# A change to a kernel

A Trainium2 kernel in raw Bass. Each change is traced through the code before it is run; then its result is given, and at the end why.

## The inputs

From the reference program:

~~~python
kernel_name = 'mk_recurrent_d1_jaxref_r8_2f67fb'
~~~

The reference program's inputs, by name, type and shape:

~~~text
L0_attn_x: float32 [4, 512, 128]
L0_attn_W_dkv: float32 [128, 32]
L0_attn_W_uk: float32 [32, 512]
L0_attn_W_uv: float32 [32, 512]
L0_attn_W_dq: float32 [128, 64]
L0_attn_W_uq: float32 [64, 512]
L0_attn_W_qr: float32 [64, 256]
L0_attn_W_kr: float32 [128, 32]
L0_attn_W_out: float32 [512, 128]
L0_attn_idx_wq: float32 [128, 256]
L0_attn_idx_wk: float32 [128, 64]
L0_attn_idx_w: float32 [4]
L0_attn_raw_delta: float32 [16]
L0_ffn_wqkv: float32 [2, 128, 1536]
L0_ffn_q_scale: float32 [2, 64]
L0_ffn_k_scale: float32 [2, 64]
L0_ffn_wo: float32 [2, 512, 128]
L0_ffn_ln_g: float32 [2, 128]
L0_ffn_ln_b: float32 [2, 128]
L0_ffn_w1: float32 [2, 128, 682]
L0_ffn_b1: float32 [2, 682]
L0_ffn_w2: float32 [2, 341, 128]
L0_ffn_b2: float32 [2, 128]
~~~

## The kernel

This version passes the check below. Parts that the changes do not touch are left out, as marked.

~~~python
from contextlib import ExitStack
import numpy as np
import concourse.bass as bass
from concourse import mybir
B, L, D = 4, 512, 128
P = 128
TILES = L // P
WIN = 64
NW_T = P // WIN
CKV, CQ, ROPE, HALF = 32, 64, 32, 16
HEADS, DH = 8, 64
IDX_HEADS = 4
TOPK = 96
FAR = TOPK - WIN
LAYERS = 2
INNER = HEADS * DH
HID = 341
HCH = [(0, 128), (128, 128), (256, HID - 256)]
PAIRS = HEADS // 2
SLOTS = 2 * WIN
# ... lines 21 to 24 left out
class Columns:
    def __init__(self):
        self.at, self.n = {}, 0
    def add(self, name, width):
        self.at[name] = (self.n, self.n + width)
        self.n += width
def layout():
# ... lines 32 to 42 stand in the diff
        r.add(name, width)
    w = Columns()
    for name, width in (("dq", CQ), ("dkv4", 128), ("kr4", 128), ("kr4p", 128), ("idxq", IDX_HEADS * DH),
                        ("idxk2", 128), ("qr", 256), ("qrp", 256), ("qkv", LAYERS * 3 * INNER),
                        ("wo", LAYERS * 4 * D), ("w1", LAYERS * 2 * HID),
                        ("w2", LAYERS * 3 * D), ("qks", LAYERS * 4), ("lng", LAYERS), ("lnb", LAYERS),
                        ("b1a", LAYERS * 3), ("b1g", LAYERS * 3), ("b2", LAYERS), ("idxw", IDX_HEADS),
                        ("delta", 1)):
        w.add(name, width)
    s = Columns()
    for name, width in (("uqT", HEADS * CQ), ("ukT", HEADS * CKV), ("uvT", HEADS * CKV), ("out", HEADS * D)):
        s.add(name, width)
    return c, r, w, s
def constants():
    c, r, _, _ = layout()
    a, rot = np.zeros((P, c.n), np.float32), np.zeros((P, r.n), np.float32)
    def put(name, v):
        to, at = (a, c.at) if name in c.at else (rot, r.at)
# ... lines 61 to 68 left out
    half = np.arange(0, DH, 2, dtype=np.float32)
# ... lines 70 to 81 left out
    sgn = np.where(p % ROPE < HALF, -1.0, 1.0)
# ... lines 83 to 91 left out
    first = (p < WIN)[:, None]
# ... lines 93 to 116 left out
class Region:
    def __init__(self, full):
        self.full, self.jobs, self.read = full, {}, []
    def start(self, pe, b, job, read, count, also=None):
        assert (b, job) not in self.jobs, (b, job)
        self.jobs[b, job] = len(self.jobs) + 1
        for done in self.read:
            pe.wait_ge(*done)
        self.read = [read(b, count)] + ([also] if also else [])
    def more(self, b, job):
        self.jobs[b, job] = len(self.jobs) + 1
    def nth(self, b, job):
        return self.jobs[b, job]
class Signal:
    def __init__(self, sem, a_pass):
        self.sem, self.a_pass = sem, a_pass
    def __call__(self, b, count):
        return self.sem, b * self.a_pass + count
class Signals:
    def __init__(self, make):
        def sem(name, a_pass):
            return Signal(make(name), a_pass)
# ... lines 139 to 205 left out
        self.x_loaded = sem("x_loaded", 16)
# ... lines 207 to 220 left out
        self.oT_ready = sem("oT_ready", 4)
        self.fT_ready = sem("fT_ready", 4)
        self.out_ready = sem("out_ready", 4)
        self.next_stats = sem("next_stats", 1)
# ... lines 225 to 230 stand in the diff
class Core:
    pass
def spin(nc, k, bank, count):
    for _ in range(count):
        nc.tensor.matmul(bank, k.spin_w, k.spin_x, start=True, stop=True)
def stage(nc, b, k):
    F, BF, FH, U32 = mybir.dt.float32, mybir.dt.bfloat16, mybir.dt.float16, mybir.dt.uint32
    ALU, ACT, AX = mybir.AluOpType, mybir.ActivationFunctionType, mybir.AxisListType
    a, C, W = k.sems, k.C, k.W
    def far_width(i):
        return WIN + P * i
    nb = b + 1
    far_at = [sum(far_width(j) for j in range(i)) for i in range(TILES + 1)]
    QTR = FAR // RB
    COLS = SLOTS + P
# ... lines 246 to 248 left out
    rS, rG, rX, rY, rZ, rW, rU = k.rS, k.rG, k.rX, k.rY, k.rZ, k.rW, k.rU
    QUERIES, IDX, HOT, KEYS, LATE = 0, 4096, 5120, 9216, 15360
# ... lines 251 to 260 left out
    V, PT, SC = carve(LATE, 2, 8, P), carve(LATE + 4 * L, 2, 4, NW_T, COLS), carve(LATE + 12 * L, 2, 4, NW_T, COLS)
    hTb, sqb, lnb, hnb, x2b = (late[:, n, :] for n in range(5))
# ... lines 263 to 271 left out
    relu, pT, S = carve(LATE, 2, 2, far_at[TILES]), carve(LATE + 8 * L, 2, HEADS, P), carve(LATE + 12 * L, TILES, HEADS, SLOTS)
# ... lines 273 to 275 left out
    hT, x1, x2, mags, nmax, rsum, rrec = k.hT, k.x1, k.x2, k.mags, k.nmax, k.rsum, k.rrec
    def pair(n):
        return (k.X, rX) if n % 2 == 0 else (k.Y, rY)
    def half(par):
# ... lines 280 to 291 left out
        c, which = group(n)
# ... lines 293 to 314 left out
    with nc.Block() as block:
        @block.tensor
        def _(pe):
            mm = nc.tensor.matmul
# ... lines 319 to 344 left out
            def last_up(j):
                off, n = HCH[j]
                at = last_layer * 2 * HID + off
# ... lines 348 to 373 left out
            def local_scores(i):
                rS.start(pe, b, f"s{i}", a.jprob_ready, i + 1)
                if i == 0:
                    pe.wait_ge(*a.soft_ready(b, 2))
                    pe.wait_ge(*a.hid_ready(b, 3 * LAYERS))
                    pe.wait_ge(*a.content_kept(b, 2))
                    pe.wait_ge(*a.qb_ready(b, 2))
                at = 0 if i == 0 else COLS // 2
# ... lines 382 to 426 left out
            def weigh(i):
# ... lines 428 to 434 left out
                for w in range(NW_T):
                    for u in range(4):
                        for q in range(4):
                            at = w * P + 32 * u
                            last = mm(k.Wb[quarter(q), at:at + 32], V[:, i % 2, 4 * w + u, quarter(q)],
                                      PT[:, i % 2, q, w, SLOTS + 32 * u:SLOTS + 32 * u + 32], start=False, stop=True,
                                      skip_group_check=True)
                last.then_inc(rW.full, 1)
            def project_out(i):
# ... lines 444 to 447 left out
                last.then_inc(rU.full, 1)
            def turn_back(i):
                rW.start(pe, b, f"fin{i}", a.out_ready, i + 1)
                pe.wait_ge(*a.fT_ready(b, i + 1))
                nc.tensor.transpose(k.Wb[:, 0:P], fT[:, :], C("ident")).then_inc(rW.full, 1)
            def turn_input():
# ... lines 454 to 458 left out
                for i in range(TILES):
                    last = nc.tensor.transpose(k.Z[:, 0, tile(i)], k.xn[:, i, :], C("ident"))
                last.then_inc(rZ.full, 1)
            def keys_read():
                if b >= 0:
                    pe.wait_ge(*a.jprob_ready(b, TILES))
# ... lines 465 to 476 stand in the diff
                if i == 0 and hp == 0:
                    pe.wait_ge(*a.ki_ready(nb, 1))
                    pe.wait_ge(*a.qi_ready(nb, 1))
                reg, r = pair(hp)
                r.start(pe, nb, f"idx{i}.{hp}", a.relu_ready, 2 * i + hp + 1)
                for j in range(2):
                    last = mm(reg[:, j, 0:far_width(i)], qiT[half(j), hp, tile(i)], kiT[half(j), 0:far_width(i)],
                              start=True, stop=True)
# ... lines 485 to 500 stand in the diff
                        at, to, width = i * P + WIN * w, 96 * i + 32 * w, (1 + w) * 32
                        last = mm(k.Wb[:, to:to + width], k.xnT[:, at:at + P], weight, start=True, stop=True)
                last.then_inc(rW.full, 1)
# ... lines 504 to 506 left out
            def qk(l, n):
                c, which = group(n)
                at = l * 3 * INNER + (1 - which) * INNER + c * 2 * P
                reg, r = pair(n)
                r.start(pe, nb, f"qk{l}.{n}", a.parts_ready, NQK * l + n + 1, a.sq_ready(nb, 2 * (NQK * l + n + 1)))
                if n == 0:
# ... lines 513 to 520 stand in the diff
                                  start=True, stop=True, skip_group_check=True)
                last.then_inc(r.full, 1)
            def square_sums(l, g):
                rW.start(pe, nb, f"ss{l}.{g}", a.clip_ready, 2 * l + g + 1)
# ... lines 525 to 530 left out
                last.then_inc(rW.full, 1)
            def spread(l, g):
                rZ.start(pe, nb, f"rn{l}.{g}", a.normed, NQK * l + 2 * g + 2)
                pe.wait_ge(*a.rn_ready(nb, 2 * l + g + 1))
                for th in range(2):
                    for u in range(2):
                        last = mm(k.Z[:, u, by_time(th)], C("pick")[half(u), tile(th)], nrm[half(u), g, :],
                                  start=True, stop=True)
                last.then_inc(rZ.full, 1)
# ... lines 540 to 545 stand in the diff
                mm(k.Ub, hT[:, WIN + i * P:WIN + (i + 1) * P], W("qkv", l * 3 * INNER + 2 * INNER, INNER),
                   start=True, stop=True).then_inc(rU.full, 1)
            def scores(l, i, m):
                reg, r = pair(i)
                if m == 0:
                    r.start(pe, nb, f"s{l}.{i}", a.prob_ready, TILES * l + i + 1)
                    for par in range(2):
                        mm(reg[:, par, :].rearrange("p (c s) -> p c s", c=PAIRS), C("ident_bf").bitcast(BF),
# ... lines 554 to 577 left out
            def weigh_values(l, i):
# ... lines 579 to 587 left out
                last.then_inc(rW.full, 1)
            def project_heads(l, i):
# ... lines 590 to 594 left out
                pe.wait_ge(k.out_loaded, 32)
                for c in range(PAIRS):
                    last = mm(k.Ub[:, tile(i)], W("wo", (l * PAIRS + c) * D, D), oT[:, c, tile(i)],
                              start=(c == 0), stop=(c == PAIRS - 1))
                last.then_inc(rU.full, 1)
            def centre(l):
                rX.start(pe, nb, f"centred{l}", a.hn_ready, l + 1)
                shifted(2 * l + 2)
                mm(k.X[:, 0, :], C("centre"), hT[:, WIN:], start=True, stop=True).then_inc(rX.full, 1)
            def variance(l):
                rY.start(pe, nb, f"var{l}", a.lnh_ready, l + 1)
                pe.wait_ge(*a.sqh_ready(nb, l + 1))
                mm(k.Y[:, 0, :], C("mean_ones"), sq[:, 0, 0, :], start=True, stop=True).then_inc(rY.full, 1)
            def up(l, j):
                off, n = HCH[j]
# ... lines 610 to 615 stand in the diff
                r.more(nb, f"up{l}.{j} linear")
                mm(reg[0:n, 1, :], W("w1", l * 2 * HID + off, n), hn, start=True, stop=True).then_inc(r.full, 1)
            def down(l):
                rU.start(pe, nb, f"down{l}", a.x2_ready, l + 1)
                for j, (off, n) in enumerate(HCH):
# ... lines 621 to 626 stand in the diff
                rope_queries(0)
                last_centre()
                content_queries(0)
# ... lines 630 to 711 left out
            if nb < B:
# ... lines 713 to 718 left out
                values(0, 2)
                scores(0, 0, 0)
                scores(0, 0, 1)
# ... lines 722 to 727 stand in the diff
                scores(0, 3, 0)
                prob_T(0, 1)
                scores(0, 3, 1)
# ... lines 731 to 735 left out
                weigh_values(0, 2)
                prob_T(0, 3)
                project_heads(0, 1)
# ... lines 739 to 744 stand in the diff
                rope_keys()
                up(0, 0)
                up(0, 1)
# ... lines 748 to 793 left out
        def _(sp):
            def swap_queries():
                sp.wait_ge(*a.qa_ready(b, 2))
                for q in range(4):
                    for e in range(2):
                        lo, hi = 32 * q + 16 * e, 32 * q + 16 * (1 - e)
                        sp.dma_start(qs[lo:lo + 16, :, :], qa[hi:hi + 16, :, :]).then_inc(a.q_swapped.sem, 16)
            loads, stores = (a.idx_loaded0, a.idx_loaded1), (a.out_stored0, a.out_stored1)
            def load_idx(n):
                i, q = n // QTR, n % QTR
                sp.wait_ge(*a.onehot_ready(b, n - 1))
                sp.dma_start(idxb[:, n % 2, :].rearrange("p (r t) -> p r t", r=RB),
                             k.scratch[q * RB:(q + 1) * RB, tile(i)].partition_broadcast(P)).then_inc(loads[n % 2].sem, 16)
            def store(i):
                sp.wait_ge(*a.out_ready(b, i + 1))
                sp.dma_start(k.out_d[b:b + 1, i * P:(i + 1) * P, :].rearrange("a p d -> (a p) d"),
                             o_sb[:, i % 2, :]).then_inc(stores[i % 2].sem, 16)
            if b >= 0:
                for n, loaded in enumerate((a.idx_loaded0, a.idx_loaded1)):
                    sp.dma_start(idxb[:, n, :].rearrange("p (r t) -> p r t", r=RB),
                                 k.scratch[n * RB:(n + 1) * RB, 0:P].partition_broadcast(P)).then_inc(loaded.sem, 16)
# ... lines 815 to 819 left out
                if b < B - 1:
                    sp.wait_ge(*a.x2_ready(b, LAYERS))
                    sp.dma_start(k.x_next[:, :, :], k.x_d[b + 1:b + 2, :, :].rearrange("a (i p) d -> p (a i) d", p=P)
                                 ).then_inc(a.x_loaded.sem, 16)
# ... lines 824 to 837 left out
            if nb < B:
                for l in range(LAYERS):
                    for i in range(TILES):
                        sp.wait_ge(*a.v_ready(nb, TILES * l + i + 1))
                        sp.dma_start(v[half(1), 0, i, :], v[half(0), 1, i, :]).then_inc(a.v_shifted.sem, 16)
# ... lines 843 to 853 left out
        def _(pool):
            def join_norm(i, e):
                pool.wait_ge(*a.jrecip_ready(b, i + 1))
                part = SC[:, i % 2, 2 * e:2 * e + 2, :, :].rearrange("p q w s -> p (q w) s")
                scale = jrec[:, i % 2, 2 * e:2 * e + 2, :].rearrange("p q w -> p (q w)")
# ... lines 859 to 866 left out
            def sum_heads(i):
                n, at = far_width(i), slice(far_at[i], far_at[i + 1])
# ... lines 869 to 871 left out
                heads = relu[:, :, :, at].rearrange("p a nb n -> p (a nb) n")
# ... lines 873 to 880 left out
                nc.gpsimd.tensor_tensor(score[:, i % 2, c0:n], score[:, i % 2, c0:n], C("far_mask"), ALU.add).then_inc(a.score_ready.sem, 1)
# ... lines 882 to 888 left out
                nc.gpsimd.tensor_tensor(pprod[:, :, :], k.soft_kr[:, :, :], k.C2("tab_a", L), ALU.mult).then_inc(a.pool_prod.sem, 1)
# ... lines 890 to 937 left out
        def _(act):
# ... lines 939 to 960 left out
                op(lnb, k.Y[:, 1, :], ACT.Ln, bias=C("eps")).then_inc(a.lnh_ready.sem, 1)
# ... lines 962 to 964 left out
            def last_gelu(j):
                off, n = HCH[j]
# ... lines 967 to 1009 left out
            def copy_OT(i):
# ... lines 1011 to 1013 left out
                for q in range(4):
                    heads = k.Wb[quarter(q), 0:2 * P].rearrange("p (w t h) -> p h w t", w=NW_T, h=HEADS)
# ... lines 1016 to 1021 left out
                op(k.rstd[:, :], k.mv[:, :, 1], ACT.Ln, bias=C("eps")).then_inc(a.next_logvar.sem, 1)
# ... lines 1023 to 1063 left out
            def inverse_norms(l, g):
                act.wait_ge(*a.clip_ready(nb, 2 * l + g + 1))
                rows = nrm[:, g, :]
# ... lines 1067 to 1069 left out
            def exps(l, i):
# ... lines 1071 to 1074 left out
                for h in range(HEADS):
                    last = op(S[:, i, h, :], reg[:, h // 4, (h % 4) * P:(h % 4 + 1) * P], ACT.Exp,
                              bias=nmax[:, i, h:h + 1], accum_out=rsum[:, i, h:h + 1])
# ... lines 1078 to 1125 left out
                op(lnr, k.Y[:, 0, :], ACT.Ln, bias=C("eps")).then_inc(a.lnh_ready.sem, 1)
# ... lines 1127 to 1135 left out
                op(gl[0:n, j % 2, :], reg[0:n, 0, :], ACT.Gelu, bias=W("b1g", 3 * l + j, 1, rows=n)).then_inc(a.gelu_ready.sem, 1)
# ... lines 1137 to 1292 left out
        def _(dve):
            ve = nc.vector
            step = k.steps
            def link(ins):
                step[0] += 1
                ins.then_inc(a.dve_step, 1)
                dve.wait_ge(a.dve_step, step[0])
# ... lines 1300 to 1311 left out
                link(ve.tensor_tensor(per_head(prod), per_head(soft[:, c, :, :]), for_heads("tab_q"), ALU.mult))
# ... lines 1313 to 1319 left out
                link(ve.tensor_tensor(per_head(prodb), per_head(soft[:, c, :, :]), for_heads("tab_b"), ALU.mult))
# ... lines 1321 to 1326 left out
            def last_hidden(j):
                off, n = HCH[j]
                dve.wait_ge(rY.full, rY.nth(b, f"up{j} linear"))
                dve.wait_ge(*a.gelu_ready(b, 3 * last_layer + j + 1))
                ve.scalar_tensor_tensor(hidb[0:n, j, :], k.Y[0:n, 1, :], W("b1a", 3 * last_layer + j, 1, rows=n),
                                        glb[0:n, j % 2, :], ALU.add, ALU.mult).then_inc(a.hid_ready.sem, 1)
# ... lines 1333 to 1344 left out
                    last = ve.tensor_scalar(onehot[:, n % 2, j, :], idxb[:, n % 2, :], C("iota")[:, j:j + 1], None, ALU.is_equal)
# ... lines 1346 to 1363 left out
            def join_norm(i, e):
                dve.wait_ge(*a.jrecip_ready(b, i + 1))
                part = SC[:, i % 2, 2 * e:2 * e + 2, :, :].rearrange("p q w s -> p (q w) s")
                scale = jrec[:, i % 2, 2 * e:2 * e + 2, :].rearrange("p q w -> p (q w)")
# ... lines 1368 to 1378 left out
            def next_moments():
                dve.wait_ge(*a.x_loaded(b, 16))
                for i in range(TILES):
                    ins = ve.bn_stats(k.stats[:, i, :], k.x_next[:, i, :])
                ins.then_inc(a.next_stats.sem, 1)
                dve.wait_ge(*a.next_stats(b, 1))
                for i in range(TILES):
                    ins = ve.bn_aggr(k.mv[:, i, :], k.stats[:, i, :])
# ... lines 1387 to 1394 left out
            def sum_heads(i):
                n, at = far_width(i), slice(far_at[i], far_at[i + 1])
# ... lines 1397 to 1401 left out
                link(ve.tensor_tensor(out, out, C("far_mask")[:, P - n:], ALU.add))
# ... lines 1403 to 1411 left out
            def keep_indices(i):
                link(ve.tensor_copy(idx_f[:, :], idx_u[:, :]))
                if i == 0:
                    link(ve.tensor_tensor(idx_f[:, :], idx_f[:, :], C("keep0"), ALU.mult))
                    link(ve.tensor_tensor(idx_f[:, :], idx_f[:, :], C("fill0"), ALU.add))
                link(ve.transpose(idx_t[:, :], idx_f[:, :]))
                ins = ve.tensor_copy(k.idx_h[:, i, :], idx_t[:, :])
                if i < TILES - 1:
                    ins.then_inc(a.far_idx_kept.sem, 1)
                    dve.wait_ge(*a.far_idx_kept(nb, i + 1))
                else:
                    ins.then_inc(a.far_idx_ready.sem, 1)
            def shift_input():
                dve.wait_ge(*a.xnT_ready(nb, 1))
                ve.tensor_copy(hT[0:64, WIN:], k.xnT[0:64, WIN:]).then_inc(a.hT_lo_ready.sem, 1)
            def shift_x1(l):
                dve.wait_ge(*a.x1_ready(nb, l + 1))
                ve.tensor_copy(hT[0:64, WIN:], x1[0:64, 1:]).then_inc(a.hT_lo_ready.sem, 1)
            def shift_x2(l):
                dve.wait_ge(*a.x2_ready(nb, l + 1))
                ve.tensor_copy(hT[0:64, WIN:], x2[0:64, 1:]).then_inc(a.hT_lo_ready.sem, 1)
# ... lines 1433 to 1449 left out
            def clip(l, g):
                dve.wait_ge(rW.full, rW.nth(nb, f"ss{l}.{g}"))
                ve.tensor_scalar(nrm[:, g, :], k.Wb[:, 0:L // 2], 1.0e-24, None, ALU.max).then_inc(a.clip_ready.sem, 1)
            def normalise(l, n):
                dve.wait_ge(*a.ab_ready(nb, 2 * (NQK * l + n + 1)))
                dve.wait_ge(rZ.full, rZ.nth(nb, f"rn{l}.{n // 2}"))
                ve.tensor_tensor(rotated(n), rotated(n), k.Z[:, n % 2, :].unsqueeze(1).broadcast_to([P, 2, L]),
                                 ALU.mult).then_inc(a.normed.sem, 1)
# ... lines 1458 to 1465 left out
            def copy_o(l, i):
                dve.wait_ge(rW.full, rW.nth(nb, f"o{l}.{i}"))
                ve.tensor_copy(oT[:, :, tile(i)], k.Wb.rearrange("p (c t) -> p c t", c=PAIRS)).then_inc(a.o_ready.sem, 1)
            def keep_windows():
                dve.wait_ge(rW.full, rW.nth(nb, "ckvs"))
                rows = k.Wb[:, 0:TILES * 96].rearrange("p (i c) -> p i c", c=96)
                ve.tensor_copy(latents, rows[:, :, 32:96]).then_inc(a.latents_kept.sem, 1)
                ve.tensor_copy(k.ckvS.rearrange("p i w d -> p i (w d)"), rows[:, :, 0:64]).then_inc(a.ckvs_ready.sem, 1)
            def mu_softplus():
                dve.wait_ge(*a.mu_log(nb, 1))
                ve.scalar_tensor_tensor(latents[:, :, 32:64], latents[:, :, 32:64], 0.0, mags[:, :, :], ALU.max,
                                        ALU.add).then_inc(a.mu_soft.sem, 1)
            def value_rest():
                dve.wait_ge(*a.value_hi(nb, 1))
                ve.tensor_tensor(latents, latents, k.CX[:, :, 0, :], ALU.subtract).then_inc(a.value_rest.sem, 1)
            def value_lo():
                dve.wait_ge(*a.value_rest(nb, 1))
                dve.wait_ge(*a.value_mid(nb, 1))
                ve.tensor_tensor(k.CX[:, :, 2, :], latents, k.CX[:, :, 1, :], ALU.subtract).then_inc(a.value_lo.sem, 1)
            def rope_softplus():
# ... lines 1486 to 1491 stand in the diff
                if l == LAYERS - 1:
                    dve.wait_ge(*a.x_kept(nb, 1))
                    ve.tensor_tensor(k.x1b, k.Ub, x, ALU.add).then_inc(a.x1_ready.sem, 1)
                else:
                    ve.tensor_tensor(x1[:, 1:], k.Ub, x, ALU.add).then_inc(a.x1_ready.sem, 1)
            def norm_hidden(l):
                dve.wait_ge(*a.rstdh_ready(nb, l + 1))
                ve.tensor_tensor(hn, k.X[:, 0, :], rn, ALU.mult).then_inc(a.hn_ready.sem, 1)
            def hidden(l, j):
                off, n = HCH[j]
# ... lines 1502 to 1504 left out
                ve.scalar_tensor_tensor(hid[0:n, j, :], reg[0:n, 1, :], W("b1a", 3 * l + j, 1, rows=n),
                                        gl[0:n, j % 2, :], ALU.add, ALU.mult).then_inc(a.hid_ready.sem, 1)
            def add_hidden(l):
                dve.wait_ge(rU.full, rU.nth(nb, f"down{l}"))
                ve.scalar_tensor_tensor(x2[:, 1:], k.Ub, W("b2", l, 1), x1[:, 1:], ALU.add, ALU.add).then_inc(a.x2_ready.sem, 1)
# ... lines 1510 to 1593 left out
            if nb < B:
# ... lines 1595 to 1600 left out
                normalise(0, 0)
                normalise(0, 1)
                normalise(0, 2)
# ... lines 1604 to 1611 stand in the diff
                recips(0, 2)
                recips(0, 3)
                copy_o(0, 1)
                copy_o(0, 2)
# ... lines 1616 to 1621 stand in the diff
                hidden(0, 2)
                add_hidden(0)
                shift_x2(0)
# ... lines 1625 to 1677 left out
def build(nc, x_d, const_d, rot_d, weights_d, setup_d, scratch, q_scratch, out_d):
    F, BF, FH, U32 = mybir.dt.float32, mybir.dt.bfloat16, mybir.dt.float16, mybir.dt.uint32
    ALU, ACT, AX = mybir.AluOpType, mybir.ActivationFunctionType, mybir.AxisListType
    cc, rr, ww, ss = layout()
    top = ExitStack()
    with top:
        def sb(name, shape, dt=F, ctx=top):
            return ctx.enter_context(nc.sbuf_tensor(name, shape, dt))
        def sem(name):
            return top.enter_context(nc.semaphore(name))
        consts = sb("consts", [P, cc.n])
        wts = sb("wts", [P, ww.n])
        m1 = sb("m1", [CQ, HEADS * CKV])
        mo = sb("mo", [P, 2, D])
        rots = sb("rots", [P, rr.n])
        x_in, x_next = sb("x_in", [P, TILES, D]), sb("x_next", [P, TILES, D])
        xn = sb("xn", [P, TILES, D])
        stats, mv, rstd = sb("stats", [P, TILES, 6]), sb("mv", [P, TILES, 2]), sb("rstd", [P, TILES])
        xnT = sb("xnT", [P, WIN + L])
        soft_kr = sb("soft_kr", [P, 2, L])
        x1, x2 = sb("x1", [P, 1 + L]), sb("x2", [P, 1 + L])
        gate, qk_scale = sb("gate", [P, L]), sb("qk_scale", [P, 2 * LAYERS, 2])
        idx_h = sb("idx_h", [P, TILES, 32], FH)
        kc4, kb4 = sb("kc4", [P, WIN + L]), sb("kb4", [P, WIN + L])
        def C(name, rows=P):
            kept, at = (consts, cc.at) if name in cc.at else (rots, rr.at)
            return kept[0:rows, at[name][0]:at[name][1]]
        def C2(tab, width):
            s = cc.at[tab + "_c"][0]
            return consts[:, s:s + 2 * width].rearrange("p (a t) -> p a t", a=2)
        def trig(name):
            s = cc.at["cos_" + name][0]
            return consts[:, s:s + 2 * L].rearrange("p (a t) -> p a t", a=2)
        def W(name, lo=0, width=None, r0=0, rows=P):
            s = ww.at[name][0] + lo
            return wts[r0:r0 + rows, s:(ww.at[name][1] if width is None else s + width)]
# ... lines 1714 to 1828 stand in the diff
        k.qk_scale = qk_scale
        k.x_next, k.C2, k.trig, k.soft_kr = x_next, C2, trig, soft_kr
        k.heads_loaded, k.out_loaded = heads_loaded, out_loaded
        k.xn, k.stats, k.mv, k.rstd = xn, stats, mv, rstd
        k.spin_w = C("mean_ones").bitcast(BF)[:, 0:P]
        k.spin_x = consts[:, cc.at["mean_ones"][0]:cc.at["centre"][1]].bitcast(BF)
        k.x_in, k.xnT, k.gate, k.idx_h, k.m1, k.mo = x_in, xnT, gate, idx_h, m1, mo
        k.x_d, k.out_d, k.scratch = x_d, out_d, scratch
        k.sems, k.steps = signals, [0]
        k.rX, k.rY, k.rZ, k.rW, k.rU, k.rS = (Region(sem(f"{r}_full")) for r in ("x", "y", "z", "w", "u", "scores"))
        k.rG = tuple(Region(sem(f"gather{n}_full")) for n in range(2))
        k.x1b = x_next[:, :, :].rearrange("p i d -> p (i d)")
# ... lines 1841 to 1847 stand in the diff
        k.mags = sb("mags", [P, TILES, ROPE])
        k.nmax, k.rsum, k.rrec = (sb(n, [P, TILES, HEADS]) for n in ("nmax", "rsum", "rrec"))
        k.jmax, k.jbias, k.jsum, k.jrec = (sb(n, [P, 2, 4, NW_T]) for n in ("jmax", "jbias", "jsum", "jrec"))
        k.OT, k.fT, k.o_sb = sb("OT", [P, 2, P]), sb("fT", [P, P]), sb("o_sb", [P, 2, D])
        for b in range(-1, B):
            stage(nc, b, k)
def kernel(**inputs):
# ... lines 1855 to 1859 left out
    _, _, ww, ss = layout()
    consts, rots = constants()
    def rows(m, n=P):
# ... lines 1863 to 1871 left out
    qks = np.stack([np.concatenate([s, s]) for l in range(LAYERS)
# ... lines 1873 to 1889 left out
    weights = np.ascontiguousarray(np.concatenate([pieces[n] for n in ww.at], 1))
    def by_head(m, width):
        return m.reshape(m.shape[0], HEADS, width).transpose(2, 1, 0).reshape(width, -1)
    heads = {"uqT": by_head(g["W_uq"], DH), "ukT": by_head(g["W_uk"], DH), "uvT": by_head(g["W_uv"], DH),
# ... lines 1894 to 1906 left out
~~~

## The check

Each version is built for the chip and then run in the instruction-level simulator with its race detector on. The run must end, and the outputs must be finite and agree with the reference within bounds. A version can fail by a data race, a semaphore race, a deadlock, NaN or inf, wrong values, a read of memory that it has not written, or a refusal by the build. The simulator fills memory that was never written with NaN and refuses most reads of bytes that still belong to an earlier tile.

## Change 1, to the kernel above

~~~diff
--- before.py
+++ after.py
@@ -32,11 +32,10 @@
     c = Columns()
     for name, width in (("ident", P), ("half_ones", 32), ("pick", 2 * P), ("mean_ones", P), ("centre", P),
                         ("cos_q", L), ("sin_q", L), ("cos_k", L), ("sin_k", L),
+                        ("mask_f0", SLOTS // 2), ("mask_f", SLOTS // 2), ("ident_bf", P // 2), ("sgn", 1), ("eps", 1), ("negpi", 1),
                         ("tab_a_c", L), ("tab_a_s", L), ("tab_q_c", P), ("tab_q_s", P), ("tab_b_c", P), ("tab_b_s", P),
                         ("tab_r_c", FAR), ("tab_r_s", FAR),
-                        ("mask_f0", SLOTS // 2), ("mask_f", SLOTS // 2), ("ident_bf", P // 2), ("far_mask", P),
-                        ("keep0", FAR), ("fill0", FAR), ("iota", TILES), ("sgn", 1), ("eps", 1),
-                        ("negpi", 1)):
+                        ("far_mask", P), ("keep0", FAR), ("fill0", FAR), ("iota", TILES)):
         c.add(name, width)
     r = Columns()
     for name, width in (("sel", 2 * P), ("mask_a", 3 * P)):
@@ -225,6 +224,9 @@
         self.next_var = sem("next_var", 1)
         self.next_logvar = sem("next_logvar", 1)
         self.xn_ready = sem("xn_ready", 1)
+        self.products_kept = sem("products_kept", 1)
+        self.biases_kept = sem("biases_kept", 1)
+        self.hidden_folded = sem("hidden_folded", 1)
         self.next_rstd = sem("next_rstd", 1)
         self.out_stored0 = sem("out_stored0", 32)
         self.out_stored1 = sem("out_stored1", 32)
@@ -465,12 +467,14 @@
                     pe.wait_ge(*a.v_kept(b, NW_T * TILES))
             def index_queries():
                 pe.wait_ge(*a.xnT_ready(nb, 1))
+                pe.wait_ge(k.rest_loaded, 80)
                 rX.start(pe, nb, "qi", a.qi_ready, 1)
                 for c in range(2):
                     last = mm(k.X[:, c, :], W("idxq", c * P, P), k.xnT[:, WIN:], start=True, stop=True)
                 last.then_inc(rX.full, 1)
             def index_keys():
                 pe.wait_ge(*a.xnT_ready(nb, 1))
+                pe.wait_ge(k.rest_loaded, 80)
                 rY.start(pe, nb, "ki", a.ki_ready, 1)
                 mm(k.Y[:, 0, :], W("idxk2"), k.xnT[:, WIN:], start=True, stop=True).then_inc(rY.full, 1)
             def index_scores(i, hp):
@@ -485,16 +489,19 @@
                 last.then_inc(r.full, 1)
             def rope_keys():
                 pe.wait_ge(*a.xnT_ready(nb, 1))
+                pe.wait_ge(k.rest_loaded, 80)
                 rZ.start(pe, nb, "kr", a.kr_soft, 1)
                 mm(k.Z[:, 0, :], W("kr4"), k.xnT[:, WIN:], start=True, stop=True)
                 mm(k.Z[:, 1, :], W("kr4p"), k.xnT[:, WIN:], start=True, stop=True).then_inc(rZ.full, 1)
             def latent_pair():
                 pe.wait_ge(*a.xnT_ready(nb, 1))
+                pe.wait_ge(k.rest_loaded, 80)
                 rZ.start(pe, nb, "ckv", a.latent_keys, 1)
                 mm(k.Z[0:CQ, 1, :], W("dq"), k.xnT[:, WIN:], start=True, stop=True)
                 mm(k.Z[:, 0, :], W("dkv4"), k.xnT[:, WIN:], start=True, stop=True).then_inc(rZ.full, 1)
             def latent_windows():
                 pe.wait_ge(*a.xnT_ready(nb, 1))
+                pe.wait_ge(k.rest_loaded, 80)
                 rW.start(pe, nb, "ckvs", a.ckvs_ready, 1)
                 for i in range(TILES):
                     for w, weight in ((0, W("dkv4", 0, CKV)), (1, W("dkv4", 3 * CKV, CKV + ROPE))):
@@ -513,8 +520,7 @@
                     shifted(2 * l + 1)
                     if l == 0:
                         keys_read()
-                if l == 0:
-                    pe.wait_ge(k.heads_loaded, 16)
+                pe.wait_ge(k.heads_loaded[l], 16)
                 for e in range(2):
                     for j in range(4):
                         last = mm(reg[quarter(j), e, :], W("qkv", at + j * DH + 32 * e, 32), hT[:, WIN:],
@@ -540,6 +546,7 @@
             def values(l, i):
                 rU.start(pe, nb, f"v{l}.{i}", a.v_ready, TILES * l + i + 1)
                 if i == 0:
+                    pe.wait_ge(k.heads_loaded[l], 16)
                     shifted(2 * l + 1)
                     if l == 0:
                         keys_read()
@@ -610,6 +617,7 @@
                 reg, r = pair(j)
                 r.start(pe, nb, f"up{l}.{j}", a.hid_ready, 3 * l + j + 1)
                 if j == 0:
+                    pe.wait_ge(*a.hidden_folded(0, 1))
                     pe.wait_ge(*a.hn_ready(nb, l + 1))
                 mm(reg[0:n, 0, :], W("w1", l * 2 * HID + HID + off, n), hn,
                    start=True, stop=True).then_inc(r.full, 1)
@@ -621,6 +629,24 @@
                     pe.wait_ge(*a.hid_ready(nb, 3 * l + j + 1))
                     last = mm(k.Ub, W("w2", (l * 3 + j) * D, D, rows=n), hid[0:n, j, :], start=(j == 0), stop=(j == 2))
                 last.then_inc(rU.full, 1)
+            def head_products():
+                pe.wait_ge(k.rest_loaded, 80)
+                rU.start(pe, nb, "heads", a.products_kept, 1)
+                for h in range(HEADS):
+                    mm(k.Ub[0:CQ, h * CKV:(h + 1) * CKV], k.S("uqT", h * CQ, CQ), k.S("ukT", h * CKV, CKV), start=True, stop=True)
+                    to = 2 * P + (h // 4) * D
+                    last = mm(k.Ub[32 * (h % 4):32 * (h % 4) + CKV, to:to + D], k.S("uvT", h * CKV, CKV),
+                              k.S("out", h * D, D), start=True, stop=True, skip_group_check=True)
+                last.then_inc(rU.full, 1)
+            def hidden_biases():
+                rW.start(pe, nb, "biases", a.biases_kept, 1)
+                for l in range(LAYERS):
+                    for j, (off, n) in enumerate(HCH):
+                        for part in range(2):
+                            at = (3 * l + j) * 2 + part
+                            last = mm(k.Wb[0:n, at:at + 1], W("w1", l * 2 * HID + part * HID + off, n), W("lnb", l, 1),
+                                      start=True, stop=True)
+                last.then_inc(rW.full, 1)
             def warm():
                 spin(nc, k, k.Z[:, 1, :], 8)
             if b >= 0:
@@ -722,6 +748,9 @@
                 scores(0, 1, 0)
                 scores(0, 1, 1)
                 values(0, 3)
+            if b < 0:
+                head_products()
+            if nb < B:
                 scores(0, 2, 0)
                 scores(0, 2, 1)
                 prob_T(0, 0)
@@ -739,6 +768,9 @@
                 weigh_values(0, 3)
                 project_heads(0, 2)
                 project_heads(0, 3)
+            if b < 0:
+                hidden_biases()
+            if nb < B:
                 index_keys()
                 centre(0)
                 variance(0)
@@ -1486,6 +1518,33 @@
                 dve.wait_ge(*a.kr_log(nb, 1))
                 ve.scalar_tensor_tensor(k.soft_kr[:, :, :], k.Z, 0.0, k.soft_kr[:, :, :], ALU.max,
                                         ALU.add).then_inc(a.kr_soft.sem, 1)
+            def fold_tables():
+                dve.wait_ge(k.rest_loaded, 80)
+                cosd, sins, neg_sins = k.sig[:, 4:5], k.sig[:, 5:6], k.sig[:, 6:7]
+                for tab, width, plus, minus in (("tab_a", L, sins, neg_sins), ("tab_q", P, sins, neg_sins),
+                                                ("tab_b", P, sins, neg_sins), ("tab_r", FAR, neg_sins, sins)):
+                    tc, ts, tt = C(tab + "_c"), C(tab + "_s"), k.soft_kr[:, 0, 0:width]
+                    link(ve.tensor_scalar(tt, tc, plus, None, ALU.mult))
+                    link(ve.tensor_scalar(tc, tc, cosd, None, ALU.mult))
+                    link(ve.scalar_tensor_tensor(tc, ts, minus, tc, ALU.mult, ALU.add))
+                    link(ve.scalar_tensor_tensor(ts, ts, cosd, tt, ALU.mult, ALU.add))
+            def keep_products():
+                dve.wait_ge(rU.full, rU.nth(nb, "heads"))
+                link(ve.tensor_copy(k.m1[:, :], k.Ub[0:CQ, 0:2 * P]))
+                ve.tensor_copy(k.mo[:, :, :], k.Ub[:, 2 * P:4 * P].rearrange("p (a d) -> p a d", a=2)).then_inc(a.products_kept.sem, 1)
+            def fold_hidden():
+                dve.wait_ge(rW.full, rW.nth(nb, "biases"))
+                for l in range(LAYERS):
+                    w1 = W("w1", l * 2 * HID, 2 * HID)
+                    link(ve.tensor_scalar(w1, w1, W("lng", l, 1), None, ALU.mult))
+                    for j, (_, rows) in enumerate(HCH):
+                        for part, name in enumerate(("b1a", "b1g")):
+                            bias, at = W(name, 3 * l + j, 1, rows=rows), (3 * l + j) * 2 + part
+                            link(ve.tensor_tensor(bias, bias, k.Wb[0:rows, at:at + 1], ALU.add))
+                done = ve.tensor_copy(k.sig[:, 7:8], k.sig[:, 6:7])
+                done.then_inc(a.biases_kept.sem, 1)
+                dve.wait_ge(*a.biases_kept(0, 1))
+                ve.tensor_copy(k.sig[:, 7:8], k.sig[:, 5:6]).then_inc(a.hidden_folded.sem, 1)
             def add_heads(l):
                 x = k.xnT[:, WIN:] if l == 0 else x2[:, 1:]
                 dve.wait_ge(rU.full, rU.nth(nb, f"wo{l}.{TILES - 1}"))
@@ -1604,8 +1663,14 @@
                 normalise(0, 3)
                 row_max(0, 0)
                 row_max(0, 1)
+            if b < 0:
+                fold_tables()
+            if nb < B:
                 recips(0, 0)
                 recips(0, 1)
+            if b < 0:
+                keep_products()
+            if nb < B:
                 row_max(0, 2)
                 row_max(0, 3)
                 copy_o(0, 0)
@@ -1616,6 +1681,9 @@
                 copy_o(0, 3)
                 add_heads(0)
                 shift_x1(0)
+            if b < 0:
+                fold_hidden()
+            if nb < B:
                 norm_hidden(0)
                 hidden(0, 0)
                 hidden(0, 1)
@@ -1714,115 +1782,85 @@
         PS = top.enter_context(nc.psum_tensor("PS", [P, 8, 512], F))
         X, Y, Z, Wb, Ub = PS[:, 0:2, :], PS[:, 2:4, :], PS[:, 4:6, :], PS[:, 6, :], PS[:, 7, :]
         signals = Signals(sem)
-        setup_ln, setup_pool = sem("setup_ln"), sem("setup_pool")
-        heads_loaded, out_loaded = sem("heads_loaded"), sem("out_loaded")
-        loaded, setup_pe, setup_act, setup_dve = (sem(n) for n in ("loaded", "setup_pe", "setup_act", "setup_dve"))
-        with ExitStack() as scope:
-            setw = sb("setw", [64, ss.n], F, scope)
-            sig = sb("sig", [P, 8], F, scope)
-            tmp_t = sb("tmp_t", [P, L], F, scope)
-            def S(name, lo, width):
-                s = ss.at[name][0] + lo
-                return setw[0:64, s:s + width]
-            with nc.Block() as block:
-                @block.sync
-                def _(sp):
-                    def weights(first, last, signal):
-                        lo, hi = ww.at[first][0], ww.at[last][1]
-                        sp.dma_start(wts[:, lo:hi], weights_d[:, lo:hi]).then_inc(signal, 16)
-                    weights("qks", "delta", loaded)
-                    sp.dma_start(consts[:, :], const_d).then_inc(loaded, 16)
-                    weights("w1", "w1", loaded)
-                    sp.dma_start(setw[:, :], setup_d).then_inc(loaded, 16)
-                    sp.dma_start(rots[:, :], rot_d).then_inc(loaded, 16)
-                    sp.dma_start(x_next[:, :, :], x_d[0:1, :, :].rearrange("a (i p) d -> p (a i) d", p=P)).then_inc(loaded, 16)
-                    weights("dq", "qrp", loaded)
-                    weights("qkv", "qkv", heads_loaded)
-                    weights("wo", "wo", out_loaded)
-                    weights("w2", "w2", out_loaded)
-                @block.tensor
-                def _(pe):
-                    pe.wait_ge(loaded, 112)
-                    for h in range(HEADS):
-                        nc.tensor.matmul(PS[0:CQ, 0, h * CKV:(h + 1) * CKV], S("uqT", h * CQ, CQ),
-                                         S("ukT", h * CKV, CKV), start=True, stop=True)
-                        nc.tensor.matmul(PS[32 * (h % 4):32 * (h % 4) + CKV, 2, (h // 4) * D:(h // 4 + 1) * D],
-                                         S("uvT", h * CKV, CKV), S("out", h * D, D),
-                                         start=True, stop=True).then_inc(setup_pe, 1)
-                    for l in range(LAYERS):
-                        for j, (off, n) in enumerate(HCH):
-                            for half in range(2):
-                                at = (3 * l + j) * 2 + half
-                                last = nc.tensor.matmul(PS[0:n, 1, at:at + 1],
-                                                        W("w1", l * 2 * HID + half * HID + off, n), W("lnb", l, 1),
-                                                        start=True, stop=True)
-                    last.then_inc(setup_pe, 1)
-                @block.scalar
-                def _(act):
-                    act.wait_ge(loaded, 112)
-                    nc.scalar.activation(sig[:, 0:1], W("delta"), ACT.Sigmoid).then_inc(setup_act, 1)
-                    act.wait_ge(setup_act, 1)
-                    nc.scalar.activation(sig[:, 1:2], sig[:, 0:1], ACT.Sin, bias=C("negpi"),
-                                         scale=float(2 * np.pi)).then_inc(setup_act, 1)
-                    nc.scalar.activation(sig[:, 2:3], sig[:, 0:1], ACT.Sin, scale=float(np.pi)).then_inc(setup_act, 1)
-                    nc.scalar.preload_act_table_set("natural_log_exp_and_others")
-                    act.wait_ge(setup_ln, 2)
-                    nc.scalar.activation(rstd[:, :], mv[:, :, 1], ACT.Ln, bias=C("eps")).then_inc(setup_act, 1)
-                    act.wait_ge(setup_act, 4)
-                    nc.scalar.activation(rstd[:, :], rstd[:, :], ACT.Exp, scale=-0.5).then_inc(setup_act, 1)
-                @block.vector
-                def _(dve):
-                    n = [0]
-                    def link(ins):
-                        n[0] += 1
-                        ins.then_inc(setup_dve, 1)
-                        dve.wait_ge(setup_dve, n[0])
-                    dve.wait_ge(loaded, 112)
-                    link(nc.vector.memset(xnT[:, 0:WIN], 0.0))
-                    link(nc.vector.memset(x1[:, 0:1], 0.0))
-                    link(nc.vector.memset(x2[:, 0:1], 0.0))
-                    scales = W("qks").rearrange("p (n e) -> p n e", e=2)
-                    for j in range(4):
-                        rows = slice(32 * j, 32 * j + 32)
-                        for e in range(2):
-                            link(nc.vector.tensor_copy(qk_scale[rows, :, e], scales[rows, :, (e + j) % 2]))
-                    link(nc.vector.memset(kc4[:, 0:WIN], 0.0))
-                    link(nc.vector.memset(kb4[:, 0:WIN], 0.0))
-                    for i in range(TILES):
-                        ins = nc.vector.bn_stats(stats[:, i, :], x_next[:, i, :])
-                    ins.then_inc(setup_ln, 1)
-                    dve.wait_ge(setup_ln, 1)
-                    for i in range(TILES):
-                        ins = nc.vector.bn_aggr(mv[:, i, :], stats[:, i, :])
-                    ins.then_inc(setup_ln, 1)
-                    dve.wait_ge(setup_act, 3)
-                    link(nc.vector.tensor_tensor(sig[:, 3:4], sig[:, 2:3], sig[:, 2:3], ALU.mult))
-                    link(nc.vector.tensor_scalar(sig[:, 4:5], sig[:, 3:4], -2.0, 1.0, ALU.mult, ALU.add))
-                    link(nc.vector.tensor_tensor(sig[:, 5:6], sig[:, 1:2], C("sgn"), ALU.mult))
-                    link(nc.vector.tensor_scalar(sig[:, 6:7], sig[:, 5:6], -1.0, None, ALU.mult))
-                    cosd, sins, neg_sins = sig[:, 4:5], sig[:, 5:6], sig[:, 6:7]
-                    for tab, width, plus, minus in (("tab_a", L, sins, neg_sins), ("tab_q", P, sins, neg_sins),
-                                                    ("tab_b", P, sins, neg_sins), ("tab_r", FAR, neg_sins, sins)):
-                        tc, ts, tt = C(tab + "_c"), C(tab + "_s"), tmp_t[:, 0:width]
-                        link(nc.vector.tensor_scalar(tt, tc, plus, None, ALU.mult))
-                        link(nc.vector.tensor_scalar(tc, tc, cosd, None, ALU.mult))
-                        link(nc.vector.scalar_tensor_tensor(tc, ts, minus, tc, ALU.mult, ALU.add))
-                        link(nc.vector.scalar_tensor_tensor(ts, ts, cosd, tt, ALU.mult, ALU.add))
-                    dve.wait_ge(setup_pe, HEADS + 1)
-                    for l in range(LAYERS):
-                        w1 = W("w1", l * 2 * HID, 2 * HID)
-                        link(nc.vector.tensor_scalar(w1, w1, W("lng", l, 1), None, ALU.mult))
-                        for j, (_, rows) in enumerate(HCH):
-                            for half, name in enumerate(("b1a", "b1g")):
-                                bias, at = W(name, 3 * l + j, 1, rows=rows), (3 * l + j) * 2 + half
-                                link(nc.vector.tensor_tensor(bias, bias, PS[0:rows, 1, at:at + 1], ALU.add))
-                    dve.wait_ge(setup_ln, 2)
-                    dve.wait_ge(setup_act, 5)
-                    for i in range(TILES):
-                        nc.vector.tensor_scalar(xn[:, i, :], x_next[:, i, :], mv[:, i, 0:1], rstd[:, i:i + 1], ALU.subtract,
-                                                ALU.mult)
-                    link(nc.vector.tensor_copy(m1[:, :], PS[0:CQ, 0, 0:HEADS * CKV]))
-                    link(nc.vector.tensor_copy(mo[:, :, :], PS[:, 2, 0:2 * D].rearrange("p (a d) -> p a d", a=2)))
+        setup_ln, x_loaded, rest_loaded = sem("setup_ln"), sem("x0_loaded"), sem("rest_loaded")
+        heads_loaded, out_loaded = (sem("heads_loaded0"), sem("heads_loaded1")), sem("out_loaded")
+        loaded, setup_act, setup_dve = (sem(n) for n in ("loaded", "setup_act", "setup_dve"))
+        sig = sb("sig", [P, 8])
+        work = sb("work", [P, 25600])
+        setw = work[0:64, 15360:15360 + ss.n]
+        def S(name, lo, width):
+            s = ss.at[name][0] + lo
+            return setw[:, s:s + width]
+        with nc.Block() as block:
+            @block.sync
+            def _(sp):
+                def weights(lo, hi, signal):
+                    sp.dma_start(wts[:, lo:hi], weights_d[:, lo:hi]).then_inc(signal, 16)
+                def named(first, last, signal):
+                    weights(ww.at[first][0], ww.at[last][1], signal)
+                soon, qkv = cc.at["negpi"][1], ww.at["qkv"][0]
+                sp.dma_start(x_next[:, :, :], x_d[0:1, :, :].rearrange("a (i p) d -> p (a i) d", p=P)).then_inc(x_loaded, 16)
+                named("qks", "delta", loaded)
+                sp.dma_start(consts[:, 0:soon], const_d[:, 0:soon]).then_inc(loaded, 16)
+                weights(qkv, qkv + 3 * INNER, heads_loaded[0])
+                named("dq", "qrp", rest_loaded)
+                named("w1", "w1", rest_loaded)
+                sp.dma_start(setw, setup_d).then_inc(rest_loaded, 16)
+                sp.dma_start(consts[:, soon:], const_d[:, soon:]).then_inc(rest_loaded, 16)
+                named("wo", "wo", out_loaded)
+                named("w2", "w2", out_loaded)
+                weights(qkv + 3 * INNER, qkv + 6 * INNER, heads_loaded[1])
+                sp.dma_start(rots[:, :], rot_d).then_inc(rest_loaded, 16)
+            @block.scalar
+            def _(act):
+                nc.scalar.preload_act_table_set("natural_log_exp_and_others")
+                act.wait_ge(loaded, 32)
+                act.wait_ge(setup_ln, 2)
+                nc.scalar.activation(rstd[:, :], mv[:, :, 1], ACT.Ln, bias=C("eps")).then_inc(setup_act, 1)
+                act.wait_ge(setup_act, 1)
+                nc.scalar.activation(rstd[:, :], rstd[:, :], ACT.Exp, scale=-0.5).then_inc(setup_act, 1)
+                nc.scalar.activation(sig[:, 0:1], W("delta"), ACT.Sigmoid).then_inc(setup_act, 1)
+                act.wait_ge(setup_act, 3)
+                nc.scalar.activation(sig[:, 1:2], sig[:, 0:1], ACT.Sin, bias=C("negpi"),
+                                     scale=float(2 * np.pi)).then_inc(setup_act, 1)
+                nc.scalar.activation(sig[:, 2:3], sig[:, 0:1], ACT.Sin, scale=float(np.pi)).then_inc(setup_act, 1)
+                nc.scalar.preload_act_table_set("natural_log_exp_and_others")
+            @block.vector
+            def _(dve):
+                n = [0]
+                def link(ins):
+                    n[0] += 1
+                    ins.then_inc(setup_dve, 1)
+                    dve.wait_ge(setup_dve, n[0])
+                link(nc.vector.memset(xnT[:, 0:WIN], 0.0))
+                link(nc.vector.memset(x1[:, 0:1], 0.0))
+                link(nc.vector.memset(x2[:, 0:1], 0.0))
+                link(nc.vector.memset(kc4[:, 0:WIN], 0.0))
+                link(nc.vector.memset(kb4[:, 0:WIN], 0.0))
+                dve.wait_ge(x_loaded, 16)
+                for i in range(TILES):
+                    ins = nc.vector.bn_stats(stats[:, i, :], x_next[:, i, :])
+                ins.then_inc(setup_ln, 1)
+                dve.wait_ge(setup_ln, 1)
+                for i in range(TILES):
+                    ins = nc.vector.bn_aggr(mv[:, i, :], stats[:, i, :])
+                ins.then_inc(setup_ln, 1)
+                dve.wait_ge(loaded, 32)
+                scales = W("qks").rearrange("p (n e) -> p n e", e=2)
+                for j in range(4):
+                    rows = slice(32 * j, 32 * j + 32)
+                    for e in range(2):
+                        link(nc.vector.tensor_copy(qk_scale[rows, :, e], scales[rows, :, (e + j) % 2]))
+                dve.wait_ge(setup_ln, 2)
+                dve.wait_ge(setup_act, 2)
+                for i in range(TILES):
+                    nc.vector.tensor_scalar(xn[:, i, :], x_next[:, i, :], mv[:, i, 0:1], rstd[:, i:i + 1], ALU.subtract,
+                                            ALU.mult)
+                dve.wait_ge(setup_act, 5)
+                link(nc.vector.tensor_tensor(sig[:, 3:4], sig[:, 2:3], sig[:, 2:3], ALU.mult))
+                link(nc.vector.tensor_scalar(sig[:, 4:5], sig[:, 3:4], -2.0, 1.0, ALU.mult, ALU.add))
+                link(nc.vector.tensor_tensor(sig[:, 5:6], sig[:, 1:2], C("sgn"), ALU.mult))
+                link(nc.vector.tensor_scalar(sig[:, 6:7], sig[:, 5:6], -1.0, None, ALU.mult))
         nc.all_engine_barrier()
         k = Core()
         k.sb, k.C, k.W, k.PS, k.X, k.Y, k.Z, k.Wb, k.Ub = sb, C, W, PS, X, Y, Z, Wb, Ub
@@ -1841,7 +1879,7 @@
         k.cqT = gate[0:CQ, :]
         k.kc4, k.kb4 = kc4, kb4
         k.CX, k.ckvS = sb("CX", [P, TILES, 3, 2 * CKV], BF), sb("ckvS", [P, TILES, NW_T, CKV])
-        k.work = sb("work", [P, 25600])
+        k.work, k.sig, k.S, k.rest_loaded = work, sig, S, rest_loaded
         k.hT, k.x1, k.x2 = sb("hT", [P, WIN + L]), x1, x2
         k.qiT, k.kiT, k.score = sb("qiT", [P, 2, L]), sb("kiT", [P, L]), sb("score", [P, 2, L])
         k.best, k.idx_u, k.idx_f, k.idx_t = sb("best", [P, FAR]), sb("idx_u", [P, FAR], U32), sb("idx_f", [P, FAR]), sb("idx_t", [P, FAR])
~~~

### Trace

1. Hunks in order.
- `layout()`: the mask, `ident_bf`, `sgn`, `eps` and `negpi` columns move ahead of the `tab_*` columns of `consts`.
- Signals: three new semaphores, `products_kept`, `biases_kept` and `hidden_folded`.
- PE: `rest_loaded` >= 80 in five projections; `heads_loaded[l]` in `qk` and `values`; `hidden_folded` in `up`.
- PE: new `head_products` (Ub, bank 7) and `hidden_biases` (Wb, bank 6), called at b = -1.
- DVE: new `fold_tables`, `keep_products` and `fold_hidden`, interleaved at b = -1.
- Setup: DMAs regrouped over semaphores; `setup_pe` and the setup PE stream removed; `sig` kept; `setw` becomes `work[0:64, 15360:15360 + ss.n]`; `tmp_t` removed.
- `k.work, k.sig, k.S, k.rest_loaded` handed over.

2. Column order. `C2` takes `_c` and `_s` as one run; each pair is still adjacent. `trig` needs `cos_x`, `sin_x` adjacent, which holds. `spin_x` runs from `mean_ones` to the end of `centre`, unchanged. The early cut `soon = cc.at["negpi"][1]` includes `sgn`, `eps` and `negpi`, the only constants that setup reads. Tables now start three columns off, but fp32 needs only element alignment. `put` finds places by name.

3. Load counts. `loaded`: qks..delta and the first constants, 32, matching `wait_ge(loaded, 32)`. `rest_loaded`: dq..qrp, w1, setw, the other constants, rots, 5 x 16 = 80. `out_loaded`: wo and w2, 32. Each half of `qkv` has its own semaphore, with 16. The Trainium skill's DMA page warns that intermediate values of a shared semaphore prove nothing; every wait here is for the full total, so no partial count is relied on. The local `x_loaded` is created as "x0_loaded", apart from the Signals name.

4. Setup ACT against DVE. ACT increments `setup_act`: Ln 1, Exp 2, Sigmoid 3, Sin 4, Sin 5. ACT waits `setup_ln` 2, which DVE raises after `x_loaded` 16 alone, so no cycle exists there. Exp waits 1, the Sins wait 3. DVE waits 2 before reading `rstd` and 5 before `sig[:, 1:3]`; all increments are from one FIFO engine. `qk_scale` follows DVE's own `loaded` wait. The four sig operations are linked, and a barrier follows. The removed `setup_pe` had its only wait in the removed DVE code.

5. Does any weight reader start before its DMA? `W("qkv")` for layer l is read in `qk` and `values`, both with the wait. The `dq`..`qrp` readers printed for nb carry 80; `qr` and `qrp` are read by PE for b >= 0, after those waits in PE order. `w1` is first read in `hidden_biases`, after `head_products` waited 80 on the same queue. `lnb`, `lng` and `b1*` belong to `loaded`, waited on before the barrier. `far_mask` and `keep0` are used after index scores, which need `index_keys` and its wait. The tables are among what is left.

6. `head_products`. For h = 0: out `Ub[0:64, 0:32]` and `Ub[0:32, 256:384]`; h = 3: `[0:64, 96:128]` and `[96:128, 256:384]`; h = 7: `[0:64, 224:256]` and `[96:128, 384:512]`. All 128 partitions of columns 256..511 and 64 of columns 0..255 are written. Both kinds now share bank 7: does a start clear damage the other? The Trainium skill's PSUM page says `first_mm` clears bits, not data, and every product here is a complete group, so nothing is added later. Operands are K = 64 at partition 0, one row position. Bank and row-tile rules hold.

7. Ub handover. `rU.start(pe, nb, "heads", a.products_kept, 1)` first waits for the reader of `values(0, 3)`, `v_ready(0, 4)`, then registers `products_kept` >= 1 for the next user. One `then_inc(rU.full, 1)` matches one job. `keep_products` waits `rU.nth(0, "heads")`, copies `m1` linked, then `mo` with the increment. Later PE users of `m1` and `mo` sit behind the next `rU.start`.

8. Can this deadlock? DVE runs `row_max(0, 0)`, `row_max(0, 1)`, `fold_tables`, `recips(0, 0)`, `recips(0, 1)`, `keep_products`, then `row_max(0, 2)`. PE runs scores 0 and 1 and `values(0, 3)` before `head_products`, and `scores(0, 2)` after. The recips need only tiles 0 and 1. The one open link is who raises `v_ready` for tile 3: the printed DVE run has no such copy, and the ACT order is left out. A copy placed behind `exps(0, 2)` would close a cycle; no printed line puts it there, and PE issues the values before those scores.

9. `setw` in `work`: `ss.n` = 512 + 256 + 256 + 1024 = 2048, so columns 15360..17407, partitions 0..63. `relu` is carved at LATE with 2 x 2 x 1024 = 4096 columns, 15360..19455, and overlaps. It is filled from index scores, which wait `ki_ready`; `index_keys` is issued after `head_products` and `hidden_biases`, so PE has finished reading S. `pT` begins at 19456 and `S` at 21504, both clear. V, PT, SC and `late` are b-stage names. 25600 columns contain the range. Other carves on lines 263 to 271 are left out.

10. `fold_tables` uses `k.soft_kr[:, 0, 0:width]` as scratch. ACT writes `soft_kr` after `rope_keys`. PE issues `rope_keys` after `centre(0)`, whose `shifted(2)` needs `shift_x1(0)`, later than `fold_tables` on DVE; so scratch use ends first. Each table step is linked: `tt` from the old `tc`, `tc` scaled, `tc` plus ts*minus, then `ts` from the old ts and `tt`. That is the removed arithmetic unchanged. Pool's `tab_a` read uses `soft_kr` produced after that chain.

11. `hidden_biases`: `at` runs 0 for (0,0,0), 7 for (1,0,1), 11 for (1,2,1); rows 128, 128, 85. `rW.start` waits for `copy_o(0, 3)`, which precedes `fold_hidden` on DVE. `fold_hidden` waits `rW.nth(0, "biases")`, so `w1` is scaled only after the unscaled products finish. It reads the same `at` columns and the same row counts.

12. Release of bank 6 and `w1`. Every bias addition is linked before `biases_kept` rises to 1, which the next `rW.start` awaits. The last copy to `sig[:, 7:8]` follows a wait on the first, then raises `hidden_folded`. `up` waits `hidden_folded(0, 1)`, value 1, never cleared. PE and ACT readers of the folded `w1` and `b1g` follow it. PE's `centre(0)` needs `shift_x1(0)`, which precedes `fold_hidden`; `norm_hidden(0)` comes after. No cycle.

13. Space: the scoped 8 KiB `setw` and 2 KiB `tmp_t` go, `sig` costs 32 bytes kept. `work` is moved, not duplicated. The twelve or so semaphores are a change of a few.

14. Weighing. No fault was found on the printed lines. What remains is the unseen ACT position of the tile 3 value copy (a deadlock if late) and unseen carves over columns 15360..17407 (a race). The riskiest new access is the PE read of `setw` inside `work`; it is closed by `pe.wait_ge(k.rest_loaded, 80)` before it and by `index_keys()` following `hidden_biases()`. The forecast is that the version passes.

Verdict before the run: it passes the check (chance of passing: 80 in 100).

### Result

The version passed the check.

## Why change 1 passed

A near version failed with a semaphore race:

~~~text
SemaphoreRace: PE (I-166) waits for semaphore $198 heads_loaded >= 16, which can be met by SP (I-55) (incremented it to 16) and also by SP (I-62) (incremented it to 32): on hardware the wait may pass after either.
~~~

From that version to this one:

~~~diff
--- before.py
+++ after.py
@@ -521,5 +521,5 @@
                     if l == 0:
                         keys_read()
-                pe.wait_ge(k.heads_loaded, 16 * (l + 1))
+                pe.wait_ge(k.heads_loaded[l], 16)
                 for e in range(2):
                     for j in range(4):
@@ -547,5 +547,5 @@
                 rU.start(pe, nb, f"v{l}.{i}", a.v_ready, TILES * l + i + 1)
                 if i == 0:
-                    pe.wait_ge(k.heads_loaded, 16 * (l + 1))
+                    pe.wait_ge(k.heads_loaded[l], 16)
                     shifted(2 * l + 1)
                     if l == 0:
@@ -1784,5 +1784,5 @@
         signals = Signals(sem)
         setup_ln, x_loaded, rest_loaded = sem("setup_ln"), sem("x0_loaded"), sem("rest_loaded")
-        heads_loaded, out_loaded = sem("heads_loaded"), sem("out_loaded")
+        heads_loaded, out_loaded = (sem("heads_loaded0"), sem("heads_loaded1")), sem("out_loaded")
         loaded, setup_act, setup_dve = (sem(n) for n in ("loaded", "setup_act", "setup_dve"))
         sig = sb("sig", [P, 8])
@@ -1803,5 +1803,5 @@
                 named("qks", "delta", loaded)
                 sp.dma_start(consts[:, 0:soon], const_d[:, 0:soon]).then_inc(loaded, 16)
-                weights(qkv, qkv + 3 * INNER, heads_loaded)
+                weights(qkv, qkv + 3 * INNER, heads_loaded[0])
                 named("dq", "qrp", rest_loaded)
                 named("w1", "w1", rest_loaded)
@@ -1810,5 +1810,5 @@
                 named("wo", "wo", out_loaded)
                 named("w2", "w2", out_loaded)
-                weights(qkv + 3 * INNER, qkv + 6 * INNER, heads_loaded)
+                weights(qkv + 3 * INNER, qkv + 6 * INNER, heads_loaded[1])
                 sp.dma_start(rots[:, :], rot_d).then_inc(rest_loaded, 16)
             @block.scalar
~~~

The change splits the `qkv` load into two DMAs, one per layer, and the first layer is meant to start before the second half has landed. The near version broke there.

In the near version both halves incremented one `heads_loaded`, and layer 0 waited `16 * (l + 1)`, that is 16. The message names that wait: I-166 on PE can be met by I-55, which brings the count to 16, and by I-62, which brings it to 32. I-55 and I-62 are the only two DMAs that increment it, `weights(qkv, qkv + 3 * INNER, heads_loaded)` and `weights(qkv + 3 * INNER, qkv + 6 * INNER, heads_loaded)`.

The rule comes from the message, and the Trainium skill's DMA page gives the mechanism: a DMA's 16 is up to 16 separate engine completions, so a later DMA's early increments can fill an earlier one's count. Layer 0 could then read weights not yet landed (not run on a chip).

`pe.wait_ge(k.heads_loaded[l], 16)` with `heads_loaded0` and `heads_loaded1` gives each wait exactly one DMA. `loaded` and `rest_loaded` may still be shared, because 32 and 80 are the totals of their two and five DMAs, and no partial value is awaited.

The trace in hindsight. The forecast was right. Step 3 decided it: one semaphore per `qkv` half, and every shared count awaited only at its full total, 32, 32 and 80.

Step 2 is false in "Tables now start three columns off": `mask_f0`, `mask_f` and `ident_bf` take 64 columns each, plus `sgn`, `eps` and `negpi`, so `tab_a_c` starts 195 columns later. Its conclusion on alignment stands.

Step 5 on `qr` and `qrp`, step 8 on `v_ready` for tile 3, step 9 on the other carves, step 10 on `shifted(2)` and step 11 on `copy_o(0, 3)` lean partly on left-out lines. The pass settles, for the simulator, that no deadlock arises in step 8 and no race in step 9.

To carry over. When one load is split into several DMAs so that work can start on the first part, check that each earlier wait has a semaphore that only its own DMA increments, or that the others increment only after that wait or after the increments it counts; while the DMAs can be in flight together, a shared semaphore is sound only where every wait asks for the total of all of them.
